# Filler matmuls on the tensor engine's stream in the first layer's MLP stage

A Trainium2 kernel in raw Bass, reviewed for correctness before it was run.

## The reference

~~~python
import numpy as np
import jax
import jax.numpy as jnp
def _softmax(x, axis=-1):
    return jax.nn.softmax(x, axis=axis)
def _gelu(x):
    return jax.nn.gelu(x, approximate=True)
def _silu(x):
    return jax.nn.silu(x)
def _sigmoid(x):
    return jax.nn.sigmoid(x)
def _layernorm(x, axis=-1, eps=1e-05):
    m = jnp.mean(x, axis=axis, keepdims=True)
    v = jnp.var(x, axis=axis, keepdims=True)
    return (x - m) / jnp.sqrt(v + eps)
def _scatter_add(tgt, idx, src, axis=0):
    return tgt.at[idx].add(src)
def _segment_sum(src, seg, n):
    return jax.ops.segment_sum(src, seg, n)
kernel_name = 'mk_seq_preln_d2_jaxref_r8_324883'
def setup_inputs(seed: int=0):
    np.random.seed(seed)
    _w = jnp.asarray
    def _L0_attn_setup():
        import jax, jax.numpy as jnp
        import numpy as np
        import math
        N_HEAD = 16
        LAYER = 1
        LAMBDA_INIT = 0.8 - 0.6 * math.exp(-0.3 * (LAYER - 1))
        key = jax.random.key(seed)
        ks = jax.random.split(key, 7)
        B, T, E = (2, 256, 256)
        s = 0.02
        return {'x': jax.random.normal(ks[0], (B, T, E), dtype=jnp.float32), 'W_attn': jax.random.normal(ks[1], (E, 3 * E), dtype=jnp.float32) * s, 'W_proj': jax.random.normal(ks[2], (E, E), dtype=jnp.float32) * s, 'lambda_q1': jax.random.normal(ks[3], (E,), dtype=jnp.float32) * 0.1, 'lambda_k1': jax.random.normal(ks[4], (E,), dtype=jnp.float32) * 0.1, 'lambda_q2': jax.random.normal(ks[5], (E,), dtype=jnp.float32) * 0.1, 'lambda_k2': jax.random.normal(ks[6], (E,), dtype=jnp.float32) * 0.1}
    _L0_attn_in = _L0_attn_setup()
    def _L0_ffn_setup():
        import jax, jax.numpy as jnp
        import numpy as np
        TARGET_SPARSITY = 0.9
        LN_EPS = 1e-05
        def ternary_quant(W):
            scale = jnp.mean(jnp.abs(W))
            q = jnp.clip(jnp.round(W / (scale + 1e-08)), -1.0, 1.0) * scale
            return W + jax.lax.stop_gradient(q - W)
        def layernorm(x, gamma, beta):
            mu = jnp.mean(x, axis=-1, keepdims=True)
            var = jnp.var(x, axis=-1, keepdims=True)
            return (x - mu) * jax.lax.rsqrt(var + LN_EPS) * gamma + beta
        key = jax.random.key(seed)
        ks = jax.random.split(key, 3)
        B, S, D, N = (4, 256, 256, 1024)
        x = jax.random.normal(ks[0], (B, S, D), dtype=jnp.float32)
        W_syn = jax.random.normal(ks[1], (N, D), dtype=jnp.float32) * (1.0 / np.sqrt(D))
        b_syn = jnp.zeros((N,), dtype=jnp.float32)
        W_out = jax.random.normal(ks[2], (D, N), dtype=jnp.float32) * (1.0 / np.sqrt(N))
        b_out = jnp.zeros((D,), dtype=jnp.float32)
        gamma = jnp.ones((D,), dtype=jnp.float32)
        beta = jnp.zeros((D,), dtype=jnp.float32)
        return {'x': x, 'W_syn': W_syn, 'b_syn': b_syn, 'W_out': W_out, 'b_out': b_out, 'gamma': gamma, 'beta': beta}
    _L0_ffn_in = _L0_ffn_setup()
    def _L1_attn_setup():
        import jax, jax.numpy as jnp
        import numpy as np
        B, S, QD = (2, 512, 256)
        H, D = (32, 64)
        INNER = H * D
        key = jax.random.key(seed)
        ks = jax.random.split(key, 6)
        scale = 1.0 / np.sqrt(QD)
        return {'hidden_states': jax.random.normal(ks[0], (B, S, QD), dtype=jnp.float32), 'Wq': jax.random.normal(ks[1], (QD, INNER), dtype=jnp.float32) * scale, 'Wk': jax.random.normal(ks[2], (QD, INNER), dtype=jnp.float32) * scale, 'Wv': jax.random.normal(ks[3], (QD, INNER), dtype=jnp.float32) * scale, 'Wo': jax.random.normal(ks[4], (INNER, QD), dtype=jnp.float32) * (1.0 / np.sqrt(INNER)), 'bo': jax.random.normal(ks[5], (QD,), dtype=jnp.float32) * 0.01}
    _L1_attn_in = _L1_attn_setup()
    def _L1_ffn_setup():
        import jax, jax.numpy as jnp
        import numpy as np
        TOP_K = 2
        key = jax.random.key(seed)
        ks = jax.random.split(key, 5)
        B, S, D, INTER, E = (4, 256, 256, 256, 8)
        x = jax.random.normal(ks[0], (B, S, D), dtype=jnp.float32)
        w1 = jax.random.normal(ks[1], (INTER, D), dtype=jnp.float32) * (1.0 / np.sqrt(D))
        w3 = jax.random.normal(ks[2], (INTER, INTER), dtype=jnp.float32) * (1.0 / np.sqrt(INTER))
        w2 = jax.random.normal(ks[3], (D, INTER), dtype=jnp.float32) * (1.0 / np.sqrt(INTER))
        wr = jax.random.normal(ks[4], (E, D), dtype=jnp.float32) * (1.0 / np.sqrt(D))
        return {'x': x, 'w1': w1, 'w3': w3, 'w2': w2, 'wr': wr}
    _L1_ffn_in = _L1_ffn_setup()
    _d = {'L0_attn_x': _L0_attn_in['x'], 'L0_attn_W_attn': _L0_attn_in['W_attn'], 'L0_attn_W_proj': _L0_attn_in['W_proj'], 'L0_attn_lambda_q1': _L0_attn_in['lambda_q1'], 'L0_attn_lambda_k1': _L0_attn_in['lambda_k1'], 'L0_attn_lambda_q2': _L0_attn_in['lambda_q2'], 'L0_attn_lambda_k2': _L0_attn_in['lambda_k2'], 'L0_ffn_W_syn': _L0_ffn_in['W_syn'], 'L0_ffn_b_syn': _L0_ffn_in['b_syn'], 'L0_ffn_W_out': _L0_ffn_in['W_out'], 'L0_ffn_b_out': _L0_ffn_in['b_out'], 'L0_ffn_gamma': _L0_ffn_in['gamma'], 'L0_ffn_beta': _L0_ffn_in['beta'], 'L1_attn_Wq': _L1_attn_in['Wq'], 'L1_attn_Wk': _L1_attn_in['Wk'], 'L1_attn_Wv': _L1_attn_in['Wv'], 'L1_attn_Wo': _L1_attn_in['Wo'], 'L1_attn_bo': _L1_attn_in['bo'], 'L1_ffn_w1': _L1_ffn_in['w1'], 'L1_ffn_w3': _L1_ffn_in['w3'], 'L1_ffn_w2': _L1_ffn_in['w2'], 'L1_ffn_wr': _L1_ffn_in['wr']}
    _x0 = _d['L0_attn_x']
    _d['L0_attn_x'] = jax.random.normal(jax.random.fold_in(jax.random.key(seed), 1), (2, 1024, 256), dtype=_x0.dtype)
    del _x0
    return _d
def reference(L0_attn_x, L0_attn_W_attn, L0_attn_W_proj, L0_attn_lambda_q1, L0_attn_lambda_k1, L0_attn_lambda_q2, L0_attn_lambda_k2, L0_ffn_W_syn, L0_ffn_b_syn, L0_ffn_W_out, L0_ffn_b_out, L0_ffn_gamma, L0_ffn_beta, L1_attn_Wq, L1_attn_Wk, L1_attn_Wv, L1_attn_Wo, L1_attn_bo, L1_ffn_w1, L1_ffn_w3, L1_ffn_w2, L1_ffn_wr):
    def _L0_attn_ref(x, W_attn, W_proj, lambda_q1, lambda_k1, lambda_q2, lambda_k2):
        import jax, jax.numpy as jnp
        import numpy as np
        import math
        N_HEAD = 16
        LAYER = 1
        LAMBDA_INIT = 0.8 - 0.6 * math.exp(-0.3 * (LAYER - 1))
        B, T, E = x.shape
        C = E // 2
        H = N_HEAD
        hd = E // H // 2
        scale = hd ** (-0.5)
        qkv = x @ W_attn
        q1 = qkv[..., 0 * C:1 * C].reshape(B, T, H, hd)
        k1 = qkv[..., 1 * C:2 * C].reshape(B, T, H, hd)
        q2 = qkv[..., 2 * C:3 * C].reshape(B, T, H, hd)
        k2 = qkv[..., 3 * C:4 * C].reshape(B, T, H, hd)
        v = qkv[..., 4 * C:6 * C].reshape(B, T, H, 2 * hd)
        lam = jnp.exp(jnp.dot(lambda_q1, lambda_k1)) - jnp.exp(jnp.dot(lambda_q2, lambda_k2)) + LAMBDA_INIT
        attn1 = jnp.einsum('bthd,bshd->bhts', q1, k1) * scale
        attn2 = jnp.einsum('bthd,bshd->bhts', q2, k2) * scale
        score = jax.nn.softmax(attn1 - lam * attn2, axis=-1)
        out = jnp.einsum('bhts,bshd->bthd', score, v)
        out = (1.0 - LAMBDA_INIT) * out.reshape(B, T, E)
        return out @ W_proj
    def _L0_ffn_ref(x, W_syn, b_syn, W_out, b_out, gamma, beta):
        import jax, jax.numpy as jnp
        import numpy as np
        TARGET_SPARSITY = 0.9
        LN_EPS = 1e-05
        def ternary_quant(W):
            scale = jnp.mean(jnp.abs(W))
            q = jnp.clip(jnp.round(W / (scale + 1e-08)), -1.0, 1.0) * scale
            return W + jax.lax.stop_gradient(q - W)
        def layernorm(x, gamma, beta):
            mu = jnp.mean(x, axis=-1, keepdims=True)
            var = jnp.var(x, axis=-1, keepdims=True)
            return (x - mu) * jax.lax.rsqrt(var + LN_EPS) * gamma + beta
        B, S, D = x.shape
        N = W_syn.shape[0]
        x_flat = x.reshape(-1, D)
        z = x_flat @ ternary_quant(W_syn).T + b_syn
        k = max(1, int(N * (1.0 - TARGET_SPARSITY)))
        topv, _ = jax.lax.top_k(z, k)
        thresh = topv[:, -1:]
        hidden = jnp.where(z >= thresh, jax.nn.relu(z), 0.0)
        out = hidden @ ternary_quant(W_out).T + b_out
        out = out.reshape(B, S, D)
        return layernorm(x + out, gamma, beta)
    def _L1_attn_ref(hidden_states, Wq, Wk, Wv, Wo, bo):
        import jax, jax.numpy as jnp
        import numpy as np
        B, S, QD = (2, 512, 256)
        H, D = (32, 64)
        INNER = H * D
        b, s, _ = hidden_states.shape
        def proj(W):
            return (hidden_states @ W).reshape(b, s, H, D).transpose(0, 2, 1, 3)
        q = jax.nn.relu(proj(Wq))
        k = jax.nn.relu(proj(Wk))
        v = proj(Wv)
        kv = jnp.einsum('bhsd,bhse->bhde', k, v)
        qkv = jnp.einsum('bhsd,bhde->bhse', q, kv)
        key_sum = k.sum(axis=2)
        normalizer = jnp.einsum('bhsd,bhd->bhs', q, key_sum)
        normalizer = jnp.clip(normalizer, 1e-06, None)[..., None]
        out = qkv / normalizer
        out = out.transpose(0, 2, 1, 3).reshape(b, s, INNER)
        return out @ Wo + bo
    def _L1_ffn_ref(x, w1, w3, w2, wr):
        import jax, jax.numpy as jnp
        import numpy as np
        TOP_K = 2
        B, S, D = x.shape
        xr = x.reshape(-1, D)
        route_probs = jax.nn.softmax(xr @ wr.T, axis=-1)
        routes_k, indices_k = jax.lax.top_k(route_probs, TOP_K)
        gates = routes_k / jnp.sum(routes_k, axis=-1, keepdims=True)
        h = jax.nn.silu(xr @ w1.T)
        h = jax.nn.silu(h @ w3.T)
        h = h @ w2.T
        out = jnp.zeros_like(xr)
        for k in range(TOP_K):
            out = out.at[indices_k[:, k]].add(gates[:, k:k + 1] * h)
        return out.reshape(B, S, D)
    x = L0_attn_x
    x = x + _L0_attn_ref(_layernorm(x, axis=-1), L0_attn_W_attn, L0_attn_W_proj, L0_attn_lambda_q1, L0_attn_lambda_k1, L0_attn_lambda_q2, L0_attn_lambda_k2)
    x = x + _L0_ffn_ref(_layernorm(x, axis=-1), L0_ffn_W_syn, L0_ffn_b_syn, L0_ffn_W_out, L0_ffn_b_out, L0_ffn_gamma, L0_ffn_beta)
    x = x + _L1_attn_ref(_layernorm(x, axis=-1), L1_attn_Wq, L1_attn_Wk, L1_attn_Wv, L1_attn_Wo, L1_attn_bo)
    x = x + _L1_ffn_ref(_layernorm(x, axis=-1), L1_ffn_w1, L1_ffn_w3, L1_ffn_w2, L1_ffn_wr)
    return x
_drawn_inputs = setup_inputs
def setup_inputs(seed=0):
    import zlib
    import numpy as np
    out = dict(_drawn_inputs(seed))
    spreads = {'L0_ffn_b_syn': (0.0, 0.567),
     'L0_ffn_b_out': (0.0, 0.374),
     'L0_ffn_gamma': (1.0, 0.2),
     'L0_ffn_beta': (0.0, 0.426)}
    factors = {'L0_attn_W_attn': 8.0,
     'L0_attn_W_proj': 8.0,
     'L0_attn_lambda_q1': 8.0,
     'L0_attn_lambda_k1': 8.0,
     'L0_attn_lambda_q2': 64.0,
     'L0_attn_lambda_k2': 64.0,
     'L1_attn_Wq': 49.096,
     'L1_attn_Wk': 31.888,
     'L1_attn_bo': 27.511,
     'L1_attn_Wv': 2.713}
    for name, (base, spread) in spreads.items():
        noise = np.random.default_rng([zlib.crc32(name.encode()), seed]).standard_normal(out[name].shape)
        drawn = base * np.exp(spread * noise) if base else spread * noise
        out[name] = jnp.asarray(drawn.astype(out[name].dtype))
    for name, factor in factors.items():
        out[name] = (out[name] * factor).astype(out[name].dtype)
    return out
~~~

## The kernel before

This version passed the check below.

Parts that the change does not touch are left out, as marked.

~~~python
import math
from contextlib import ExitStack
import concourse.bass as bass
from concourse import mybir
F32 = mybir.dt.float32
F32R = mybir.dt.float32r
U32 = mybir.dt.uint32
ALU = mybir.AluOpType
ACT = mybir.ActivationFunctionType
AX = mybir.AxisListType
P = 128
EPS = 1e-5
LAMBDA_INIT = 0.8 - 0.6 * math.exp(-0.3 * 0)
def as_f32(ap):
    return ap.bitcast(F32)
class Dims:
    def __init__(self, x, w_syn, wq):
        self.B, self.S, self.E = x.shape
        self.TOK = self.B * self.S
        self.NT = self.TOK // P
        self.CH = 512
        self.TPC = self.CH // P
# ... lines 23 to 31 left out
class Store:
# ... lines 33 to 35 left out
    def sb(self, name, shape, dt=F32):
        return self.ctx.enter_context(self.nc.sbuf_tensor(f"{self.stage}_{name}", shape, dt))
    def ps(self, name, shape):
        return self.ctx.enter_context(self.nc.psum_tensor(f"{self.stage}_{name}", shape, F32))
    def sem(self, name):
        s = self.ctx.enter_context(self.nc.semaphore(f"{self.stage}_{name}"))
# ... lines 42 to 100 left out
def stage_qkv(nc, d, io, keep, scratch):
    with ExitStack() as ctx:
        st = Store(nc, ctx, "qkv")
        X, ident, kst = keep["X"], keep["ident"], keep["kst"]
        q_dram, vall = scratch["qk"], keep["v"]
        w_raw = st.sb("w_raw", [P, d.KT, 3 * d.E])
        w_hi = st.sb("w_hi", [P, d.KT, 3 * d.E], F32R)
        w_lo = st.sb("w_lo", [P, d.KT, 3 * d.E], F32R)
        NQ = 2 * d.E // P
# ... lines 110 to 140 left out
        with nc.Block() as block:
# ... lines 142 to 168 left out
            def _(pool):
                link = chain(pool, gp)
                link(nc.gpsimd.memset(ident[:], 0.0))
                nc.gpsimd.affine_select(out=ident[:], in_=ident[:], compare_op=ALU.not_equal, fill=1.0, base=0,
                                        pattern=[[-1, P]], channel_multiplier=1).then_inc(id_ok, 1)
                pool.wait_ge(id_ok, 1)
# ... lines 175 to 182 left out
            def _(dve):
# ... lines 184 to 197 left out
                def low_qk(c):
                    for j in range(NQ):
# ... lines 200 to 202 left out
                        if j < NQ // 2:
                            nc.vector.scalar_tensor_tensor(
                                out=qk_lo[:, c % 2, j, :], in0=ps_q[:, j, :], scalar=qs[:, 0:1],
                                in1=as_f32(qk_hi[:, c % 2, j, :]), op0=ALU.mult, op1=ALU.subtract)\
                                .then_inc(qk_lo_ok, 1)
                        else:
                            nc.vector.tensor_tensor(qk_lo[:, c % 2, j, :], ps_q[:, j, :],
                                                    as_f32(qk_hi[:, c % 2, j, :]), ALU.subtract).then_inc(qk_lo_ok, 1)
# ... lines 211 to 241 left out
            def _(act):
# ... lines 243 to 258 left out
                for c in range(d.NC):
# ... lines 260 to 263 left out
                    for j in range(NQ):
# ... lines 265 to 267 left out
                        nc.scalar.activation(qk_hi[:, c % 2, j, :], ps_q[:, j, :], ACT.Copy,
                                             scale=qs[:, 0:1] if j < NQ // 2 else 1.0).then_inc(qk_hi_ok, 1)
                    if c + 1 < d.NC:
                        high(c + 1)
# ... lines 272 to 280 left out
            def _(pe):
                def turn(c):
# ... lines 283 to 285 left out
                    for k in range(d.KT):
                        for j in range(d.TPC):
                            ins = nc.tensor.transpose(ps_t[:, k, j * P:(j + 1) * P],
                                                      xn[:, c % 2, j, k * P:(k + 1) * P], ident[:])
                        ins.then_inc(xt_ps, 1)
                pe.wait_ge(id_ok, 1)
                turn(0)
                pe.wait_ge(row_ok, 1)
                nc.tensor.matmul(ps_v[:, 0, 0, 0:1], row[0:1, :], one[0:1, 0:1], start=True, stop=True)\
                    .then_inc(col_ok, 1)
                pe.wait_ge(w_lo_ok, d.KT)
                for c in range(d.NC):
# ... lines 298 to 308 left out
                    for j in range(2):
                        if c == 0:
                            pe.wait_ge(qs_ok, 1)
                        else:
                            pe.wait_ge(v_ok, 2 * (c - 1) + j + 1)
                        for i in range(2):
# ... lines 315 to 320 left out
STACK_LOADS = 12
ROW2 = 64
def load_stack(d, keep, scratch, g, sp, sem):
    b, h0 = g // (d.NG // d.B), g % (d.NG // d.B) * d.G
    qst, kst = keep["qst"][g % len(keep["qst"])], keep["kst"][g % len(keep["kst"])]
    for base, dst, parts in ((0, qst, (0, 1, 0)), (d.E, kst, (0, 0, 1))):
        for n, part in enumerate(parts):
            src = scratch["qk"][part, b, base + h0 * d.HD:base + (h0 + d.G) * d.HD, :]
            for r in range(2):
                rows = slice(ROW2 * r + n * d.HD, ROW2 * r + (n + 1) * d.HD)
                if dst is qst:
                    half = src.rearrange("(j r e) (a t) -> r e a j t", r=2, e=d.HD, t=d.CH)[r]
                else:
                    half = src.rearrange("(j r e) t -> r e j t", r=2, e=d.HD)[r]
                sp.dma_start(as_f32(dst[rows]), half).then_inc(sem, 16)
def stage_attention(nc, d, io, keep, scratch):
    with ExitStack() as ctx:
        st = Store(nc, ctx, "att")
        AO, ident, qst, kst, tern, sc, vall = (keep[n] for n in ("AO", "ident", "qst", "kst", "tern", "sc", "v"))
        NS = d.S // P
        NB = d.S // d.CH
        HD, G = d.HD, d.G
        PAIRS = G // 2
        RING = len(qst)
        PR = 6
        LEAD = 4
        LAG = 2
        HALF = d.CH // 2
        SUM_AT = 2
        HM = PAIRS * d.TPC * NB
        NR = G * d.TPC
# ... lines 352 to 358 left out
        BANKS = 3
# ... lines 360 to 375 left out
        SPG = NS * NB
        HALVES = NB * d.NG
        STEPS = NS * HALVES
        NMD = 4
        END = STEPS + LAG + 4
# ... lines 381 to 393 left out
        for u in range(STEPS):
            for c in range(2):
                slot = 2 * (u + LAG) + (1 if u % NS == 0 else c)
                values.setdefault(slot, []).append((u, c))
        def loaded(g):
            return 16 * STACK_LOADS * (g // RING + (0 if g % RING == 0 else 1))
        def place(kind, v):
            return items.index((kind, v, 0)) + 1
        with nc.Block() as block:
            @block.sync
            def _(sp):
# ... lines 405 to 410 left out
                for i, name in enumerate(("W_syn", "W_out")):
                    sp.dma_start(w_raw[:, i, :].rearrange("p (a n) -> p a n", n=d.E if i == 0 else d.N),
                                 io["L0_ffn_" + name].rearrange("(a p) n -> p a n", p=P)).then_inc(wt_in[i], 16)
                load_group(1)
# ... lines 415 to 426 left out
            def _(pool):
                link = chain(pool, gp)
                nc.gpsimd.memset(ones[:], 1.0).then_inc(ones_ok, 1)
                link(nc.gpsimd.tensor_copy(keep["ident_b"][:], ident[:]))
                pool.wait_ge(m_rd, place("sum", 0))
                pool.wait_ge(exp_in, 1)
# ... lines 433 to 442 left out
            def _(pe):
                done = [0]
                def side_unit(kind, v, m):
# ... lines 446 to 450 left out
                    if kind == "max":
# ... lines 452 to 454 left out
                        for r in range(2):
                            rows = slice(ROW2 * r, ROW2 * r + 3 * HD)
                            ins = nc.tensor.matmul(ps_m[:, n % 2, r, :], qst[g % RING][rows, v % NB, j, t * P:(t + 1) * P],
                                                   kst[g % RING][rows, j, half * d.CH:(half + 1) * d.CH],
                                                   start=True, stop=True)
                    elif kind == "sum":
                        pe.wait_ge(ones_ok, 1)
                        pe.wait_ge(sum_ok, 2)
                        ins = nc.tensor.matmul(ps_m[:, n % 2, 0, 0:2], ones[:], abs_sum[:], start=True, stop=True)
                    elif kind == "nm":
                        pe.wait_ge(nm_ok, v + 1)
                        ins = nc.tensor.transpose(ps_m[0:NR, n % 2, 0, 0:P], nm[:], ident[:])
                    else:
                        pe.wait_ge(o_rd, v + 1)
                        for j in range(d.TPC):
                            ins = nc.tensor.transpose(ps_m[:, n % 2, 0, j * P:(j + 1) * P],
                                                      osb[:, v % NB, j * P:(j + 1) * P], ident[:])
                    ins.then_inc(m_ps, 1)
                def score_pair(u, j):
# ... lines 474 to 480 left out
                    for r in range(2):
                        rows = slice(ROW2 * r, ROW2 * r + 3 * HD + 2)
                        ins = nc.tensor.matmul(ps_s[:, (n + r) % BANKS, :], kst[g % RING][rows, j, s * P:(s + 1) * P],
                                               qst[g % RING][rows, t, j, :], start=True, stop=True)
                    ins.then_inc(sc_ps, 1)
                def value_half(u, c):
# ... lines 487 to 491 left out
                    if s == 0 and c:
                        return
                    cols = slice(c * HALF, (c + 1) * HALF) if s else slice(0, d.CH)
                    for h in range(G):
                        ins = nc.tensor.matmul(ps_o[32 * h:32 * h + 32, cols], vall[:, NS * b + s, h0 + h, :],
                                               prob[:, u % PR, h, cols], start=s == 0,
                                               stop=s == NS - 1 and c == 1)
                    ins.then_inc(pv_ok, 1 if s else 2)
                def keep_busy(k, bank):
                    nc.tensor.matmul(bank, ones[:], vall[:, k, :, :].rearrange("p h e -> p (h e)"),
                                     start=True, stop=True)
                pe.wait_ge(ones_ok, 1)
                for n, x in enumerate(side[-1]):
                    side_unit(*x)
                    if n > HM + 2:
                        keep_busy(n - HM - 3, ps_s[:, n % BANKS, :])
                for u in range(END):
                    todo = side[u]
                    for j in range(PAIRS):
# ... lines 511 to 515 left out
                        if 2 * u + j <= 2 * LAG:
                            keep_busy(2 * u + j, ps_o[:])
                        for v in values.get(2 * u + j, []):
                            value_half(*v)
# ... lines 520 to 522 left out
            def _(act):
# ... lines 524 to 529 left out
                for u in range(END):
                    for j in range(PAIRS if u < STEPS else 0):
                        n = G * u + 2 * j
                        if j == 0 and u >= PR:
# ... lines 534 to 546 left out
            def _(dve):
                link = chain(dve, dv)
                for n, (kind, v, m) in enumerate(items):
                    dve.wait_ge(m_ps, n + 1)
                    if kind == "max":
                        nc.vector.reduce_max(mx[:, v % 2, :, m], ps_m[:, n % 2], AX.X).then_inc(m_rd, 1)
                        if m == HM - 1:
                            dve.wait_ge(m_rd, n + 1)
                            nc.vector.tensor_reduce(nm[:], mx[:, v % 2].rearrange("p r (c b) -> p (r c) b", b=NB),
                                                    AX.X, ALU.max, negate=True).then_inc(nm_ok, 1)
                    elif kind == "sum":
                        nc.vector.tensor_scalar(sc[:], ps_m[:, n % 2, 0, 0:2], 1.0 / (d.N * d.E), None, ALU.mult)\
                            .then_inc(m_rd, 1)
                    elif kind == "nm":
# ... lines 561 to 564 left out
                        nc.vector.tensor_tensor(nm_lo[:, v % 2, :], src, as_f32(nm_hi[:, v % 2, :]),
                                                ALU.subtract).then_inc(m_rd, 1)
                    else:
                        g, t = v // NB, v % NB
                        b, h0, t0 = g // (d.NG // d.B), g % (d.NG // d.B) * G, t * d.TPC
# ... lines 570 to 576 left out
def stage_mlp(nc, d, io, keep):
    with ExitStack() as ctx:
        st = Store(nc, ctx, "mlp")
        X, AO, ident, sc = (keep[n] for n in ("X", "AO", "ident", "sc"))
        tern, ident_b = keep["tern"], keep["ident_b"]
        KEEP = max(1, int(d.N * (1.0 - 0.9)))
        NN = d.N // P
        NH = d.N // d.CH
        TPC = d.TPC
        ROUNDS = 4
        AIM = KEEP - 4.0
        SPREAD0, SLOPE = 1.3095, 173.0
        DEPTH = 4
        XN = st.sb("xn", [P, d.NT, d.E])
        Z = st.sb("z", [P, d.NT, d.N])
        ws_t = st.sb("ws_t", [P, d.KT * d.N], F32R)
        wo_t = st.sb("wo_t", [P, d.KT * d.N])
        wp = st.sb("wp", [P, d.KT, d.E])
        bs_hi = st.sb("bs_hi", [P, d.N], F32R)
        bs_lo = st.sb("bs_lo", [P, d.N], F32R)
# ... lines 597 to 625 left out
        ps_t = st.ps("ps_t", [P, d.KT, d.CH])
        ps_p = st.ps("ps_p", [P, 2, d.CH])
        ps_z = st.ps("ps_z", [P, 2, d.N])
        w_in = [st.sem(f"w_in{i}") for i in range(3)]
# ... lines 630 to 646 left out
        def steps(s):
            return [c if 0 <= c < d.NC else None for c in (s, s - 1, s - 2, s - 3)]
        def out_bank(t):
            last_two = t // TPC + DEPTH - 1 >= d.NC and t % TPC >= 2
            return (ps_t if last_two else ps_p)[:, t % 2, 0:d.E]
        with nc.Block() as block:
            @block.sync
            def _(sp):
                sp.dma_start(wp[:], io["L0_attn_W_proj"].rearrange("(k p) n -> p k n", p=P)).then_inc(w_in[0], 16)
                sp.dma_start(below[:, 0, :], io["L0_ffn_b_syn"].rearrange("(a n) -> a n", a=1)
                             .to_broadcast([P, d.N])).then_inc(w_in[1], 16)
# ... lines 658 to 688 left out
            def _(dve):
# ... lines 690 to 731 left out
                def next_level(c, r):
                    cs = slice(TPC * c, TPC * (c + 1))
                    LEV, CNT = lev[:, cs], cnt[:, cs]
# ... lines 735 to 747 left out
                    if r == 0:
                        link(nc.vector.scalar_tensor_tensor(out=t1[:], in0=CNT, scalar=1.0 / SLOPE, in1=zsd[:, cs],
                                                            op0=ALU.mult, op1=ALU.mult))
                        link(nc.vector.tensor_tensor(t1[:], t1[:], LEV, ALU.add))
                    else:
                        nc.vector.tensor_tensor(t1[:], clo[:, cs], chi[:, cs], ALU.subtract)
                        link(nc.vector.tensor_tensor(t2[:], hi[:, cs], lo[:, cs], ALU.subtract))
# ... lines 755 to 771 left out
                def threshold(c):
                    cs = slice(TPC * c, TPC * (c + 1))
                    LEV, THR = lev[:, cs], thr[:, cs]
# ... lines 775 to 787 left out
                def settle(c):
                    cs = slice(TPC * c, TPC * (c + 1))
                    dve.wait_ge(any_ps, c + 1)
                    link(nc.vector.tensor_scalar(flag[:, 1:2], ps_p[:, 0, d.E:d.E + 1], 0.5, None, ALU.is_gt))
                    link(nc.vector.tensor_copy(flag_i[:], flag[:, 1:2]))
                    some = dve.value_load(flag_i[0:1, 0:1], min_val=0, max_val=1)
# ... lines 794 to 885 left out
            def _(act):
                def evacuate(items):
                    for kind, i in items:
# ... lines 889 to 891 left out
                        if kind == "z":
                            dst = Z[:, i, :]
                        else:
                            dst = ht[:, i % TPC, :]
                            if i >= TPC:
# ... lines 897 to 927 left out
                for s in range(d.NC + DEPTH - 1):
# ... lines 929 to 944 left out
                    if s < 2:
                        act.wait_ge(wo_ps, s + 1)
                        nc.scalar.activation(wo_t[:, s * d.N:(s + 1) * d.N], ps_p[:].rearrange("p a n -> p (a n)"),
                                             ACT.Copy).then_inc(wo_ok, 1)
                    if enter is not None and enter + 1 < d.NC:
# ... lines 950 to 961 left out
            def _(pe):
# ... lines 963 to 967 left out
                def attended(c):
                    if c:
                        pe.wait_ge(lo_ok, d.KT * c)
                    for k in range(d.KT):
                        for j in range(TPC):
                            ins = nc.tensor.transpose(ps_t[:, k, j * P:(j + 1) * P],
                                                      AO[:, TPC * c + j, k * P:(k + 1) * P], ident[:])
                        ins.then_inc(at_ps, 1)
                def project(c):
                    pe.wait_ge(w_in[0], 16)
                    pe.wait_ge(at_ok, d.KT * (c + 1))
                    for j in range(TPC):
                        out = ps_t[:].rearrange("p k n -> p (k n)")[:, j * d.E:(j + 1) * d.E]
                        for k in range(d.KT):
                            ins = nc.tensor.matmul(out, at[:, k, j * P:(j + 1) * P], wp[:, k, :], start=k == 0,
                                                   stop=k == d.KT - 1)
                    ins.then_inc(pr_ps, 1)
                def turn(c):
                    pe.wait_ge(xn_ok, c + 1)
                    for k in range(d.KT):
                        for j in range(TPC):
                            ins = nc.tensor.transpose(ps_t[:, k, j * P:(j + 1) * P],
                                                      XN[:, TPC * c + j, k * P:(k + 1) * P], ident[:])
                        ins.then_inc(t_ps, 1)
                def expand(t):
                    c, j = t // TPC, t % TPC
                    pe.wait_ge(lo_ok, d.KT * (c + 1))
                    if t == 0:
                        pe.wait_ge(ws_ok, d.KT)
                        pe.wait_ge(bs_ok, 1)
                        pe.wait_ge(on, 1)
                    dst = slot("z", t)
                    for n in range(NH):
                        cols = slice(n * d.CH, (n + 1) * d.CH)
                        for k in range(d.KT):
                            x, w = slice(j * P, (j + 1) * P), slice(k * d.N + n * d.CH, k * d.N + (n + 1) * d.CH)
                            mm_split(nc, dst[:, cols], xt_hi[:, k, x], xt_lo[:, k, x], ws_t[:, w], None, k == 0,
                                     False)
                        nc.tensor.matmul(dst[:, cols], share[:], bs_hi[:, cols], start=False, stop=False)
                        ins = nc.tensor.matmul(dst[:, cols], share[:], bs_lo[:, cols], start=False, stop=True)
                    ins.then_inc(ring_ps, 1)
                def turn_hidden(t):
                    dst = slot("h", t)
                    pe.wait_ge(hid_ok, t + 1)
                    for n in range(NN):
                        ins = nc.tensor.transpose(dst[:, n * P:(n + 1) * P], hid[:, t % 2, n * P:(n + 1) * P],
                                                  ident[:])
                    ins.then_inc(ring_ps, 1)
                def reduce(t):
                    pe.wait_ge(ring_rd, nth("h", t))
                    if t == 0:
                        pe.wait_ge(wo_ok, 2)
                    c, j = t // TPC, t % TPC
                    if j < 2 and c:
                        pe.wait_ge(o_rd, TPC * c)
                    elif j >= 2 and c + DEPTH - 1 < d.NC:
                        pe.wait_ge(o_rd, t - 1)
                    for n in range(NN):
                        ins = nc.tensor.matmul(out_bank(t), ht[:, t % TPC, n * P:(n + 1) * P],
                                               wo_t[:, n * d.E:(n + 1) * d.E], start=n == 0, stop=n == NN - 1)
                    ins.then_inc(o_ps, 1)
                def any_row(c, outputs):
                    pe.wait_ge(on, 1)
                    pe.wait_ge(flag_ok, c + 1)
                    if outputs:
                        pe.wait_ge(o_rd, outputs)
                    nc.tensor.matmul(ps_p[:, 0, d.E:d.E + 1], ones[:], flag[:, 0:1], start=True, stop=True)\
                        .then_inc(any_ps, 1)
                def turn_syn():
                    for k in range(d.KT):
                        for a in range(NN):
                            ins = nc.tensor.matmul(ps_z[:, k, a * P:(a + 1) * P],
                                                   tern[:, 0, a * d.E + k * P:a * d.E + (k + 1) * P], ident_b[:],
                                                   start=True, stop=True)
                        ins.then_inc(ws_ps, 1)
                def turn_out(half):
                    if half:
                        pe.wait_ge(wo_ok, half)
                    for q in range(2 * d.TPC):
                        a, m = (2 * d.TPC * half + q) // d.KT, q % d.KT
                        ins = nc.tensor.matmul(ps_p[:, q // d.TPC, q % d.TPC * P:(q % d.TPC + 1) * P],
                                               tern[:, 1, m * d.N + a * P:m * d.N + (a + 1) * P], ident_b[:],
                                               start=True, stop=True)
                    ins.then_inc(wo_ps, 1)
                attended(0)
                turn_syn()
                project(0)
                for s in range(d.NC + DEPTH - 1):
                    enter, _, settles, leave = steps(s)
                    if enter is not None:
                        turn(enter)
                    if leave is not None:
                        turn_hidden(TPC * leave)
                        turn_hidden(TPC * leave + 1)
                    if enter is not None:
                        expand(TPC * enter)
                        expand(TPC * enter + 1)
                    if leave is not None:
                        turn_hidden(TPC * leave + 2)
                        turn_hidden(TPC * leave + 3)
                    for j in (0, 1):
                        if leave is not None:
                            reduce(TPC * leave + j)
                        if enter is not None:
                            expand(TPC * enter + j + 2)
                    if s < 2:
                        turn_out(s)
                    if enter is not None and enter + 1 < d.NC:
                        attended(enter + 1)
                    if leave is not None:
                        reduce(TPC * leave + 2)
                    if enter is not None and enter + 1 < d.NC:
                        project(enter + 1)
                    if leave is not None:
                        reduce(TPC * leave + 3)
                    if settles is not None:
                        any_row(settles, 0 if leave is None else TPC * leave + (2 if enter is None else TPC))
def general_threshold(nc, dve, first, end, Z, work, top, thr, keep):
    with dve.Fori(first, end) as t:
        dve.drain()
        nc.vector.tensor_copy(work[:, 0, :], Z[:, bass.ds(t, 1), :].rearrange("p a n -> p (a n)"))
        for r in range((keep - 1) // 8):
            dve.drain()
            nc.vector.max(top[:, 0, :], work[:, r % 2, :])
            dve.drain()
            nc.vector.match_replace(out=work[:, (r + 1) % 2, :], in_to_replace=top[:, 0, :],
                                    in_values=work[:, r % 2, :], imm_value=-3.0e38)
        r = (keep - 1) // 8
        dve.drain()
        nc.vector.max(top[:, 0, :], work[:, r % 2, :])
        dve.drain()
        nc.vector.tensor_copy(thr[:, bass.ds(t, 1)], top[:, 0, (keep - 1) % 8:(keep - 1) % 8 + 1])
def stage_keys(nc, d, io, keep):
    with ExitStack() as ctx:
        st = Store(nc, ctx, "key")
        X, ident = keep["X"], keep["ident"]
        xt_hi, xt_lo, M, ksum, wq_raw = (keep[n] for n in ("xt_hi", "xt_lo", "M", "ksum", "wq_raw"))
        NI = d.INNER // d.CH
        CPB = d.CH // P
        TPB = d.S // P
        HW = P // 2
        UN = NI * d.B
        NP = 2
        xn = st.sb("xn", [P, d.TPC, d.E])
        xk_hi = st.sb("xk_hi", [P, d.NT, d.E], F32R)
        xk_lo = st.sb("xk_lo", [P, d.NT, d.E], F32R)
        raw = wq_raw[:, 2:4]
        w_hi = st.sb("w_hi", [P, 4, 2 * d.CH], F32R)
        w_lo = st.sb("w_lo", [P, 4, 2 * d.CH], F32R)
        k_hi = st.sb("k_hi", [P, 2, d.CH], F32R)
        k_lo = st.sb("k_lo", [P, 2, d.CH], F32R)
        g_hi = st.sb("g_hi", [P, d.KT, d.CH], F32R)
        g_lo = st.sb("g_lo", [P, d.KT, d.CH], F32R)
        bd = xn[:].rearrange("p j e -> p (j e)")[:, 0:d.CH]
        bd_hi = st.sb("bd_hi", [P, d.CH], F32R)
        bd_lo = st.sb("bd_lo", [P, d.CH], F32R)
        mask = st.sb("mask", [P, P])
        ones = st.sb("ones", [P, P])
        k_sum = st.sb("k_sum", [P, 2, d.CH])
        bo = st.sb("bo", [P, d.E])
        w = [NormWork(st, d.TPC, str(c)) for c in range(d.NC)]
        ps_k = st.ps("ps_k", [P, 2, d.CH])
        ps_g = st.ps("ps_g", [P, 2, d.KT, d.CH])
        ps_s = st.ps("ps_s", [P, d.CH])
        ps_v = st.ps("ps_v", [P, d.CH])
        w_in = [st.sem(f"w_in{i}") for i in range(2)]
        wq_in, bo_in = st.sem("wq_in"), st.sem("bo_in")
        dv, gp, const_ok, xb_ok = st.sem("dv"), st.sem("gp"), st.sem("const_ok"), st.sem("xb_ok")
        w_h, w_l = st.sem("w_h"), st.sem("w_l")
        xn_ok, t_ps, hi_ok, lo_ok, xk_h, xk_ok = (
            st.sem(n) for n in ("xn_ok", "t_ps", "hi_ok", "lo_ok", "xk_h", "xk_ok"))
        k_ps, k_h, k_ok, g_ps, g_h, g_ok = (st.sem(n) for n in ("k_ps", "k_h", "k_ok", "g_ps", "g_h", "g_ok"))
        acc_ok, s_ps = st.sem("acc_ok"), st.sem("s_ps")
        s_ok, v_ps, bd_ok, bd_h, bd_l, m_ps, m_ok = (
            st.sem(n) for n in ("s_ok", "v_ps", "bd_ok", "bd_h", "bd_l", "m_ps", "m_ok"))
        WV_SPLIT, WO_SPLIT, WK_SPLIT = 4, 1, 6
        PREP = {1: 2, 3: 3}
        V_STEP, M_STEPS = 1, (4, 6)
        def turned(c):
            return ps_k if c < NP else ps_g[:, 1]
        with nc.Block() as block:
            @block.sync
            def _(sp):
                sp.dma_start(bo[:], io["L1_attn_bo"].rearrange("(a n) -> a n", a=1).to_broadcast([P, d.E]))\
                    .then_inc(bo_in, 16)
                for i in range(3 * NI):
                    n, name = i // 3, ("Wk", "Wv", "Wo")[i % 3]
                    src, dst = io["L1_attn_" + name], raw[:, i % 2, :]
                    if i >= 2:
                        sp.wait_ge(w_l, i - 1)
                    if name == "Wo":
                        sp.dma_start(dst.rearrange("p (c n) -> p c n", c=CPB),
                                     src[n * d.CH:(n + 1) * d.CH, :].rearrange("(c p) n -> p c n", p=P))\
                            .then_inc(w_in[i % 2], 16)
                    else:
                        sp.dma_start(dst.rearrange("p (k n) -> p k n", k=d.KT),
                                     src[:, n * d.CH:(n + 1) * d.CH].rearrange("(k p) n -> p k n", p=P))\
# ... lines 1165 to 1184 left out
            def _(dve):
# ... lines 1186 to 1239 left out
                for u in range(UN):
                    n, b = u // d.B, u % d.B
                    for t in range(TPB):
# ... lines 1243 to 1247 left out
                        if t == 0:
                            if u >= 2:
                                dve.wait_ge(s_ps, u - 1)
                            nc.vector.tensor_scalar(k_sum[:, u % 2, :], ps_k[:, i % 2, :], 0.0, None, ALU.max)\
                                .then_inc(acc_ok, 1)
                        else:
                            dve.wait_ge(acc_ok, i)
                            nc.vector.scalar_tensor_tensor(out=k_sum[:, u % 2, :], in0=ps_k[:, i % 2, :], scalar=0.0,
# ... lines 1256 to 1342 left out
            def _(pe):
                def prepare(c):
# ... lines 1345 to 1347 left out
                    for k in range(d.KT):
                        for j in range(d.TPC):
                            ins = nc.tensor.transpose(turned(c)[:, k, j * P:(j + 1) * P],
                                                      xn[:, j, k * P:(k + 1) * P], ident[:])
                        ins.then_inc(t_ps, 1)
                def keys(i):
# ... lines 1354 to 1385 left out
                def finish(u, step):
                    n = u // d.B
                    if step == 0:
                        pe.wait_ge(acc_ok, TPB * (u + 1))
                        if u:
                            pe.wait_ge(s_ok, u)
                        nc.tensor.matmul(ps_s[:], ones[:], k_sum[:, u % 2, :], start=True, stop=True)\
                            .then_inc(s_ps, 1)
                    if step == V_STEP:
# ... lines 1395 to 1405 left out
                    if step in M_STEPS:
# ... lines 1407 to 1411 left out
                        for c in (2 * j, 2 * j + 1):
                            cols, wo = slice(c * P, (c + 1) * P), slice(c * d.E, (c + 1) * d.E)
                            ins = mm_split(nc, ps_v[:, (c % 2) * d.E:(c % 2 + 1) * d.E], bd_hi[:, cols],
                                           bd_lo[:, cols], w_hi[:, 3, wo], w_lo[:, 3, wo], True, True)
                        ins.then_inc(m_ps, 1)
                for c in range(NP):
# ... lines 1418 to 1432 left out
def stage_queries(nc, d, io, keep):
    with ExitStack() as ctx:
        st = Store(nc, ctx, "qry")
        X, ident = keep["X"], keep["ident"]
        xt_hi, xt_lo, M, ksum, wq_raw = (keep[n] for n in ("xt_hi", "xt_lo", "M", "ksum", "wq_raw"))
        NI = d.INNER // d.CH
        CPB = d.CH // P
        TPB = d.S // P
        HW = P // 2
        HPB = d.CH // HW
        UN = d.NT * NI
# ... lines 1444 to 1463 left out
        def split_at(u):
            b, n = u // (NI * TPB), u % (NI * TPB)
            return (b, n) if n < NI and b < d.B else None
        with nc.Block() as block:
            @block.sync
# ... lines 1469 to 1548 left out
            def _(pe):
# ... lines 1550 to 1560 left out
                def turn(u):
# ... lines 1562 to 1564 left out
                    for c in range(CPB):
                        ins = nc.tensor.transpose(ps_t[:, u % 2, c * P:(c + 1) * P], qn[:, u % 2, c * P:(c + 1) * P],
                                                  ident[:])
                    ins.then_inc(t_ps, 1)
                def result(u):
# ... lines 1570 to 1589 left out
def stage_routed(nc, d, io, keep, out):
    with ExitStack() as ctx:
        st = Store(nc, ctx, "rt")
        X, ident = keep["X"], keep["ident"]
        NE = io["L1_ffn_wr"].shape[0]
        TPC = d.TPC
# ... lines 1596 to 1634 left out
        HALVES = TPC // 2
        with nc.Block() as block:
# ... lines 1637 to 1774 left out
            def _(pe):
                for i in range(3):
                    pe.wait_ge(w_in[i], 16)
                    dst = ps_a[:] if i == 2 else ps_2[:, i, :]
                    for k in range(d.KT):
                        for a in range(d.KT):
                            ins = nc.tensor.transpose(dst[:, k * d.E + a * P:k * d.E + (a + 1) * P],
                                                      raw[:, i, a, k * P:(k + 1) * P], ident[:])
                    ins.then_inc(wt_ps, 1)
                pe.wait_ge(w_in[3], 16)
                flat_l = ps_l[:].rearrange("p t e -> p (t e)")
                for k in range(d.KT):
                    ins = nc.tensor.transpose(flat_l[:, k * NE:(k + 1) * NE], wr_raw[:, k * P:(k + 1) * P],
                                              ident[0:NE, 0:NE])
                ins.then_inc(wt_ps, 1)
                def turn(c):
# ... lines 1791 to 1793 left out
                    for k in range(d.KT):
                        for j in range(TPC):
                            ins = nc.tensor.transpose(ps_th[c % 2][:, k, j * P:(j + 1) * P],
                                                      xn[:, c % 2, j, k * P:(k + 1) * P], ident[:])
                        ins.then_inc(t_ps, 1)
                def route(c):
# ... lines 1800 to 1809 left out
                def layer1(c):
                    x = slice(c * d.CH, (c + 1) * d.CH)
                    if c < 2:
                        pe.wait_ge(lo_ok, d.KT * (d.NC - 1 + c))
                    else:
                        pe.wait_ge(h1_ok, d.KT * (c - 1))
                    for m in range(d.KT):
# ... lines 1817 to 1859 left out
                for k in range(d.KT):
                    ins = nc.tensor.transpose(flat_l[:, k * NE:(k + 1) * NE], acc[:, k * P:(k + 1) * P],
                                              ident[0:NE, 0:NE])
                ins.then_inc(a_ps, 1)
                pe.wait_ge(acc_ok, 2)
# ... lines 1865 to 1868 left out
INS = ["L0_attn_x", "L0_attn_W_attn", "L0_attn_W_proj", "L0_attn_lambda_q1", "L0_attn_lambda_k1",
# ... lines 1870 to 1872 left out
def two_layers(nc, io, out):
    d = Dims(io["L0_attn_x"], io["L0_ffn_W_syn"], io["L1_attn_Wq"])
    with ExitStack() as ctx:
        keep = {
            "X": ctx.enter_context(nc.sbuf_tensor("residual", [P, d.NT, d.E], F32)),
            "ident": ctx.enter_context(nc.sbuf_tensor("ident", [P, P], F32)),
        }
        with ExitStack() as att:
            scratch = {
                "qk": nc.dram_tensor("qk_parts", [2, d.B, 2 * d.E, d.S], F32).ap(),
                "qk_out": [att.enter_context(nc.semaphore(f"qk_out{i}")) for i in range(2)],
            }
            keep["AO"] = att.enter_context(nc.sbuf_tensor("att_out", [P, d.NT, d.E], F32))
            keep["tern"] = att.enter_context(nc.sbuf_tensor("ternary", [P, 2, d.KT * d.N], mybir.dt.bfloat16))
            keep["ident_b"] = att.enter_context(nc.sbuf_tensor("ident_b", [P, P], mybir.dt.bfloat16))
            keep["sc"] = att.enter_context(nc.sbuf_tensor("weight_scales", [P, 2], F32))
            with ExitStack() as stacks:
                for name, shape in (("qst", [P, d.S // d.CH, d.G // 2, d.CH]), ("kst", [P, d.G // 2, d.S])):
                    keep[name] = [stacks.enter_context(nc.sbuf_tensor(f"{name}{i}", shape, F32R)) for i in range(3)]
                keep["qk_lo"] = stacks.enter_context(nc.sbuf_tensor("qk_lo", [P, 2, 2 * d.E // P, d.CH], F32R))
                keep["v"] = stacks.enter_context(nc.sbuf_tensor("v_rows", [P, d.NT, d.H, 32], F32))
# ... lines 1894 to 1896 left out
        with ExitStack() as lin:
            def sb(name, shape, dt=F32):
                return lin.enter_context(nc.sbuf_tensor("lin_" + name, shape, dt))
# ... lines 1900 to 1907 left out
def kernel(**inputs):
# ... lines 1909 to 1913 left out
    for name in INS:
        a = np.ascontiguousarray(inputs[name])
        arrays[name] = a
        io[name] = nc.dram_tensor(name, a.shape, mybir.dt.from_np(a.dtype), kind="ExternalInput").ap()
    shape = arrays["L0_attn_x"].shape
    out = nc.dram_tensor("out", shape, F32, kind="ExternalOutput").ap()
# ... lines 1920 to 1923 left out
~~~

## The change

The change keeps the tensor engine active while it would otherwise idle in the MLP stage, so that its clock does not drop back to the slow rate. A small helper issues throwaway products of `ident` and `wp` into columns of `ps_p` that hold no results. It runs around the activation transposes of each entering chunk and ahead of the vote on whether a chunk needs the general threshold. No result reads the product, so the numbers should stay as they were.

~~~diff
--- before.py
+++ after.py
@@ -1048,15 +1048,20 @@
                         ins = nc.tensor.matmul(ps_p[:, q // d.TPC, q % d.TPC * P:(q % d.TPC + 1) * P],
                                                tern[:, 1, m * d.N + a * P:m * d.N + (a + 1) * P], ident_b[:],
                                                start=True, stop=True)
                     ins.then_inc(wo_ps, 1)
+                def keep_busy(n):
+                    for _ in range(n):
+                        nc.tensor.matmul(ps_p[:, 1, d.E:], ident[:], wp[:, 1, :], start=True, stop=True)
                 attended(0)
                 turn_syn()
                 project(0)
                 for s in range(d.NC + DEPTH - 1):
                     enter, _, settles, leave = steps(s)
                     if enter is not None:
+                        keep_busy(6 if enter == 0 else 9)
                         turn(enter)
+                        keep_busy(4 if enter == 0 else 7)
                     if leave is not None:
                         turn_hidden(TPC * leave)
                         turn_hidden(TPC * leave + 1)
                     if enter is not None:
@@ -1080,8 +1085,9 @@
                         project(enter + 1)
                     if leave is not None:
                         reduce(TPC * leave + 3)
                     if settles is not None:
+                        keep_busy(4)
                         any_row(settles, 0 if leave is None else TPC * leave + (2 if enter is None else TPC))
 def general_threshold(nc, dve, first, end, Z, work, top, thr, keep):
     with dve.Fori(first, end) as t:
         dve.drain()
~~~

## The check

The check is the build for the chip, then a run in the instruction-level simulator with its race detector on. The run must end, and the outputs must be finite and agree with the reference within bounds. The ways it can end:

A. it passes
B. a data race: two accesses to the same memory (SBUF, PSUM or DRAM) that nothing orders, a PSUM bank conflict among them
C. a semaphore race: a wait that different increments can meet, or an increment or clear that is not ordered with a wait and can change what the wait sees
D. deadlock or hang: instructions wait on each other for ever, whether the build finds the cycle, the simulator stops, or the run times out
E. NaN or inf turns up in an output or on the way
F. wrong values: finite, but they differ from the reference by more than the check allows
G. a read of memory that was never written or still holds another tile's data, or an access out of bounds
H. the build refuses the kernel: no space, an operand or instruction that the hardware rules do not allow, or a check of the builder such as low-precision accumulation
I. the chip stops the program with an error

## The review, before the run

Sizes: 2048 tokens, `NC` = 4, `TPC` = 4, `KT` = 2, `d.E` = 256, `CH` = 512, `DEPTH` = 4, so `s` runs 0 to 6. `ps_p` is `[P, 2, 512]` fp32, two whole banks. The helper writes `ps_p[:, 1, d.E:]`, the upper half of bank 1.

**Operands: safe.** `ident[:]` is 128x128 and `wp[:, 1, :]` is 128x256, both fp32. The output is 128x256 inside one bank. The first call follows `project(0)`, which has `pe.wait_ge(w_in[0], 16)`, so `wp` has been loaded.

**Accumulation bits: safe.** `start=True` clears bank 1's bits on every quadrant. All calls lie between complete groups: each `reduce(t)` ends with `stop=n == NN - 1` before the next helper call, in PE program order.

**Semaphores: safe.** The helper increments nothing and waits on nothing. No count changes, so no new deadlock arises.

**`turn_out` data in bank 1.** `turn_out(0)` fills both banks, and ACT copies all of `ps_p[:]` into `wo_t`. The nine fillers at `s` = 1 come before `turn_out(1)`'s `pe.wait_ge(wo_ok, half)`. They do follow `project(1)`, which waits `at_ok` up to `KT * 2`. ACT's block under `enter + 1 < d.NC` comes after its `wo_t` copy. If that block makes the `at` copies, `at_ok` covers the earlier read. The same holds for `turn_out(1)` with `project(2)` at `s` = 2. The ACT body is not shown, so this rests on its mirroring the PE order.

**Fillers around `turn(enter)`.** They run for `s` = 0 to 3. The first `reduce` comes later in trip 3, so no MLP output is in `ps_p` yet. `any_row(0, 0)` at `s` = 2 uses bank 0 only. Safe apart from the point above.

**Fillers before `any_row`: least trust.** These run at `s` = 2, 3, 4 and 5. At `s` = 2 no output is live.

At `s` = 3, `leave` = 0. `out_bank(3)` has `last_two` false, since 0 + 3 >= 4 fails, so output 3 sits in `ps_p[:, 1, 0:256]`. `reduce(3)` waits `o_rd` >= 2, which clears output 1, then increments `o_ps`. The evacuating engine may now read output 3 from bank 1. PE meanwhile goes straight on to `keep_busy(4)`, which writes bank 1 at columns 256 to 511. The wait that would cover output 3 is `pe.wait_ge(o_rd, outputs)` with `outputs` = 4, and it sits inside `any_row`, after the fillers. Nothing orders the read against the four writes.

At `s` = 4, `leave` = 1. Output 5 goes to `ps_p` bank 1. Outputs 6 and 7 go to `ps_t`, and their `reduce` calls take neither `o_rd` branch, because `c + DEPTH - 1 < d.NC` is 4 < 4. The fillers again precede the wait for `o_rd` >= 6. At `s` = 5 the same happens with output 9 and the wait for 10.

The columns are disjoint, so no value is damaged byte for byte. The bank is the same on all four quadrants, however. The Trainium skill's page "PSUM — Partial Sum Buffer" says that a tensor-engine write and another engine's access to one bank and quadrant collide even at disjoint columns, so guarding must go by bank.

The existing code follows that rule. `any_row` writes only column 256 of bank 0, which no output uses, yet it waits on `o_rd` before writing.

The timing also favours overlap. The read of output 3 becomes possible when `reduce(3)` finishes, and that is when the fillers start.

The remaining way to pass is a detector that compares only bytes. The wait in `any_row` argues against that.

**Numerics.** Results do not depend on the fillers unless a collision corrupts a read, and the race report would come first.

A 0.18, B 0.75, C 0.01, D 0.01, E 0.01, F 0.02, G 0.01, H 0.005, I 0.005

Forecast: B

## The result

The version failed with a data race.

~~~text
PsumBankConflict: PSUM bank conflict (core 0): DVE READ(mlp_ps_p) and the earlier PE WRITE(mlp_ps_p) both use PSUM bank 3, partitions 0-31, and nothing orders them: the earlier instruction is PE instruction #2752 and engine DVE is only synchronized with PE instructions through #2748. Two engines may not access one 2048-byte PSUM bank within the same 32-partition quadrant at the same time, reads included and whether or not their bytes overlap (here partitions 0-127 on PE and 0-127 on DVE): the bank is one single-ported RAM per partition and the hardware does not arbitrate. On trn2 the NEFF runs to completion and NRT reports TRAINIUM_NC_ERROR_TYPE_PSUM_COLLISION (NRT_EXEC_COMPLETED_WITH_ERR, code 1004), a colliding read can return corrupted data and a colliding Activation or DVE write is mostly dropped; measured for every pairing of a PE write, an Activation read or write and a DVE read or write in one block, clean across quadrants and across banks. Order the two with a semaphore wait, or put them on different banks. (neuron-cc's scheduler fences such pairs, in a pass concourse does not run; Tile serializes the accesses to each PSUM bank.)
Prior Instruction I-7754 :  PE Matmult out=[dt.float32@mlp_ps_p_set+768:[[1024, 128], [1, 256]]] in=[dt.float32@mlp_wp_set+256:[[512, 128], [1, 256]], dt.float32@ident_set:[[128, 128], [1, 128]]] start_tensor_calc=True stop_tensor_calc=True tile_size=(128, 128) tile_position=(0, 0) 
Current Instruction I-6329 : DVE TensorScalarPtr wait:S[mlp_o_ps]>=4 out=[dt.float32@mlp_xn_set+768:[[4096, 128], [1, 256]]] in=[dt.float32@mlp_ps_p_set+512:[[1024, 128], [1, 256]], dt.float32@weight_scales_set+1:[[2, 128], [1, 1]], dt.float32@mlp_xn_set+768:[[4096, 128], [1, 256]]] op0=AluOpType.mult reverse0=False op1=AluOpType.add reverse1=False apply_transpose=False is_tensor_scalar_addr=False is_scalar_tensor_tensor=True is_tensor_tensor_scan=False negate_second_output=False  update:S[mlp_o_rd]++1
~~~

## The repair

A later version passed the same check. Against the failing version:

~~~diff
--- before.py
+++ after.py
@@ -1043,30 +1043,35 @@
                 def turn_out(half):
                     if half:
                         pe.wait_ge(wo_ok, half)
                     for q in range(2 * d.TPC):
                         a, m = (2 * d.TPC * half + q) // d.KT, q % d.KT
                         ins = nc.tensor.matmul(ps_p[:, q // d.TPC, q % d.TPC * P:(q % d.TPC + 1) * P],
                                                tern[:, 1, m * d.N + a * P:m * d.N + (a + 1) * P], ident_b[:],
                                                start=True, stop=True)
                     ins.then_inc(wo_ps, 1)
-                def keep_busy(n):
+                def keep_busy(n, kind, i):
+                    dst = slot(kind, i)
                     for _ in range(n):
-                        nc.tensor.matmul(ps_p[:, 1, d.E:], ident[:], wp[:, 1, :], start=True, stop=True)
+                        nc.tensor.matmul(dst[:, 0:d.E], ident[:], wp[:, 1, :], start=True, stop=True)
                 attended(0)
                 turn_syn()
                 project(0)
+                pe.wait_ge(ws_ok, d.KT)
                 for s in range(d.NC + DEPTH - 1):
                     enter, _, settles, leave = steps(s)
+                    follows = ("z", TPC * enter) if leave is None else ("h", TPC * leave)
                     if enter is not None:
-                        keep_busy(6 if enter == 0 else 9)
+                        keep_busy(6 if enter == 0 else 9, *follows)
                         turn(enter)
-                        keep_busy(4 if enter == 0 else 7)
+                        keep_busy(4 if enter == 0 else 7, *follows)
+                    else:
+                        keep_busy(6, *follows)
                     if leave is not None:
                         turn_hidden(TPC * leave)
                         turn_hidden(TPC * leave + 1)
                     if enter is not None:
                         expand(TPC * enter)
                         expand(TPC * enter + 1)
                     if leave is not None:
                         turn_hidden(TPC * leave + 2)
                         turn_hidden(TPC * leave + 3)
@@ -1080,19 +1085,18 @@
                     if enter is not None and enter + 1 < d.NC:
                         attended(enter + 1)
                     if leave is not None:
                         reduce(TPC * leave + 2)
                     if enter is not None and enter + 1 < d.NC:
                         project(enter + 1)
                     if leave is not None:
                         reduce(TPC * leave + 3)
                     if settles is not None:
-                        keep_busy(4)
                         any_row(settles, 0 if leave is None else TPC * leave + (2 if enter is None else TPC))
 def general_threshold(nc, dve, first, end, Z, work, top, thr, keep):
     with dve.Fori(first, end) as t:
         dve.drain()
         nc.vector.tensor_copy(work[:, 0, :], Z[:, bass.ds(t, 1), :].rearrange("p a n -> p (a n)"))
         for r in range((keep - 1) // 8):
             dve.drain()
             nc.vector.max(top[:, 0, :], work[:, r % 2, :])
             dve.drain()
~~~

## Which parts matter

Each of these was run through the same check:

- only the part of the repair at lines 1089 to 1089 (from `keep_busy(4)`) of the failing version: passed the check

## Why

The fault is the call `keep_busy(4)` placed in front of `any_row(...)`. The helper writes `ps_p[:, 1, d.E:]`, the upper half of the second bank of `ps_p`, and waits on nothing. The lower half of that bank holds MLP outputs that another engine still has to read.

**The trip.** The DVE instruction in the message writes `mlp_xn_set+768`. Rows of `XN` are 256 wide and 768 / 256 = 3, so it evacuates output tile 3. Its wait `S[mlp_o_ps]>=4` agrees, since `reduce(3)` makes the fourth increment. `steps(3)` gives `enter` = 3, `settles` = 1 and `leave` = 0, so `reduce(3)` and the fillers after it belong to trip `s` = 3.

**The bank.** For output 3, `last_two` needs 0 + 3 >= 4 and is false. `out_bank(3)` is therefore `ps_p[:, 1, 0:256]`. The message shows the read at `mlp_ps_p_set+512` and the write at `mlp_ps_p_set+768`: columns 0 to 255 and 256 to 511 of the same 512-column bank, all 128 partitions. The message calls it bank 3, which fits two banks of `ps_t` coming before `ps_p`.

**The order.**
1. PE runs the matmuls of `reduce(3)`, and the last one increments `o_ps` to 4.
2. PE goes straight on to `keep_busy(4)`, four matmuls without a wait.
3. PE reaches `pe.wait_ge(o_rd, outputs)` inside `any_row`, with `outputs` = 0 + 4.
4. DVE, freed by step 1, reads output 3 and then increments `o_rd`.

Steps 2 and 4 have no order between them. The first `o_rd` wait that covers the read of output 3 comes after the fillers. The tool's numbers fit: DVE is synchronized through PE #2748 and the conflict is with #2752, four later. That makes #2748 the last matmul of `reduce(3)` and #2752 the fourth filler. This numbering is inferred from the count.

The message states the rule that makes disjoint columns no defence: the bank and quadrant count, "whether or not their bytes overlap".

**The repair.** The line that removes the fault is the deletion of `keep_busy(4)`. The run of that part alone passed, with the other fillers still writing `ps_p[:, 1, d.E:]`. This is a cure: the writes that nothing ordered against the read are gone. The price is that PE has no filler work before the vote.

The other repair lines are not needed to pass this check: the new `dst = slot(kind, i)`, `follows`, the `else` branch with `keep_busy(6, *follows)`, and `pe.wait_ge(ws_ok, d.KT)`. They move the remaining fillers to the buffer that `slot` returns and add some in the trips where no chunk enters. `slot` is not printed, so what it waits for is not settled.

Keeping the fillers but calling them after `any_row` would put them behind the `o_rd` wait: 4, 6 and 10 at `s` = 3, 4 and 5, which covers outputs 3, 5 and 9. That variant was not run.

By the code, outputs 5 and 9 were exposed in the same way at `s` = 4 and 5. The tool reported one conflict, so no run shows those separately.

## On a chip

It can do harm on a chip: if a filler's write overlaps DVE's read in time, the run can end with `PSUM_COLLISION` (status 1004), and the sum that DVE writes to `XN` for output tile 3 can be computed from corrupted data. This rests on the Trainium skill's page "PSUM — Partial Sum Buffer", which reports the collision as measured on trn2 also for disjoint columns of one bank, and on the tool's message. Whether the two overlap in a given run depends on timing, and no chip run is shown.

## The review in hindsight

The review was right, and it named the place, the trip and the output tile that the tool then reported.

The deciding step was to work out `out_bank(3)` with numbers and set it beside the position of the wait: "The wait that would cover output 3 is `pe.wait_ge(o_rd, outputs)` with `outputs` = 4, and it sits inside `any_row`, after the fillers." It then judged the conflict by bank instead of by column. It found a precedent in the kernel: `any_row` writes a column that no output uses and still waits on `o_rd`.

Its doubt about the fillers around `turn(enter)`, which it could tie only to ACT code that is left out, is closed for this check. The version that dropped only `keep_busy(4)` kept those fillers on the same bank and passed.

## What to carry to other kernels

When throwaway matmuls are added to keep the tensor engine busy, treat their target as a real write: list every read and write of that PSUM bank by another engine and find what orders each one against the new write. Unused columns are not free space, because two engines collide by bank and 32-partition quadrant, as the Trainium skill's page "PSUM — Partial Sum Buffer" states. Check on which side of the existing wait the new instruction lands. Here the needed wait was inside the next call on the engine's stream, and the fillers stood in front of it.
